# A change to a kernel

A Trainium2 kernel in raw Bass. Each change is traced through the code before it is run; then its result is given, and at the end why.

## The inputs

The reference program's inputs, by name, type and shape:

~~~text
x: float32 [32, 64, 512]
ctx_4096: float32 [32, 64, 512]
L0_xattn_Wq: float32 [64, 64]
L0_xattn_bq: float32 [64]
L0_xattn_Wk: float32 [64, 64]
L0_xattn_bk: float32 [64]
L0_xattn_Wv: float32 [64, 64]
L0_xattn_bv: float32 [64]
L0_xattn_Wo: float32 [64, 64]
L0_xattn_bo: float32 [64]
L0_ffn_W_gate: float32 [512, 8]
L0_ffn_b_gate: float32 [8]
L0_ffn_W_e: float32 [8, 512, 512]
L0_ffn_b_e: float32 [8, 512]
L1_xattn_Wq: float32 [512, 512]
L1_xattn_Wk: float32 [512, 128]
L1_xattn_Wv: float32 [512, 128]
L1_xattn_Wo: float32 [512, 512]
L1_ffn_w_gate: float32 [1376, 512]
L1_ffn_b_gate: float32 [1376]
L1_ffn_w_up: float32 [1376, 512]
L1_ffn_b_up: float32 [1376]
L1_ffn_w_down: float32 [512, 1376]
L1_ffn_b_down: float32 [512]
~~~

## The kernel

This version passes the check below. Parts that the changes do not touch are left out, as marked.

~~~python
import concourse.bass as bass
from concourse import mybir
from contextlib import ExitStack
F32 = mybir.dt.float32
F32R = mybir.dt.float32r
BF16 = mybir.dt.bfloat16
I32 = mybir.dt.int32
U32 = mybir.dt.uint32
ALU = mybir.AluOpType
ACT = mybir.ActivationFunctionType
AX = mybir.AxisListType
P = 128
BATCH, SEQ, DIM = 32, 64, 512
TILES = BATCH * SEQ // P
KD = DIM // P
# ... lines 16 to 19 left out
EXPERTS = 8
EW = KD * DIM
REGION = BATCH * SEQ + P
BLOCKS = 2 * TILES + EXPERTS - 1
KVH, GROUP, HD = 8, 4, 16
# ... lines 25 to 27 left out
TG = 4
def after(eng, *counts, tick):
    for n, (sem, value) in enumerate(counts):
        if not isinstance(value, int):
            eng.wait_ge(sem, value)
            if n == len(counts) - 1 or eng.engine == mybir.EngineType.SP:
                eng.sem_inc(tick, 1)
        elif value > 0:
            eng.wait_ge(sem, value)
def slot_full(t, par):
    return 16 * (t // 2 + 1) if isinstance(t, int) else t * 8 + (16 - 8 * par)
def upto(t, tiles):
    return min(t, tiles) if isinstance(t, int) else t
def pipelined(eng, tiles, stages):
    last_lag = max(lag for _, lag in stages)
    first = last_lag + 2 + last_lag % 2
    until = first + (tiles - first) // 2 * 2
    def peeled(s):
        for stage, lag in stages:
            if 0 <= s - lag < tiles:
                stage(s - lag, (s - lag) % 2)
    for s in range(first):
        peeled(s)
    with eng.Fori(first // 2, until // 2) as i:
        for odd in range(2):
            for stage, lag in stages:
                stage(2 * i + (odd - lag), (odd - lag) % 2)
    for s in range(until, tiles + last_lag):
        peeled(s)
class Ctx:
# ... lines 58 to 60 left out
    def sb(self, name, shape, dt=F32):
        return self.stack.enter_context(self.nc.sbuf_tensor(self.prefix + name, shape, dt))
    def pb(self, name):
        return self.stack.enter_context(self.nc.psum_tensor(self.prefix + name, [P, 512], F32))
# ... lines 65 to 72 left out
                first = 0
                for n in range(1, len(numbers) + 1):
                    if n == len(numbers) or numbers[n] != numbers[n - 1] + 1:
                        pool.sem_clear(range(numbers[first], numbers[n - 1] + 1))
                        first = n
def block_diagonal(ap):
    return ap[0:64, 0:64], ap[64:128, 64:128]
def layer0_phase(nc, shared, a):
    with ExitStack() as stack:
        c = Ctx(nc, stack, "a_")
        sb, pb, sem = c.sb, c.pb, c.sem
        wq, wk, wv, wo = (sb(n, [P, P]) for n in ("wq", "wk", "wv", "wo"))
        bq, bk = sb("bq", [P, 2, 64]), sb("bk", [P, 2, 64])
        bv, bo = sb("bv", [P, 1]), sb("bo", [P, 1])
        wg, bg = sb("wg", [P, KD, EXPERTS]), sb("bg", [P, EXPERTS])
        ident = sb("ident", [P, P])
        ctx_in, x_in, x_res, xn, xn2 = (sb(n, [P, 2, DIM]) for n in ("ctx_in", "x_in", "x_res", "xn", "xn2"))
        qT, kT, score, probT, attn, xT = (sb(n, [P, 2, DIM]) for n in ("qT", "kT", "score", "probT", "attn", "xT"))
        minus_half = sb("minus_half", [P, 1])
        v = sb("v", [P, 2, H0, LH + 1])
        wstage = sb("wstage", [P, 2, 1024])
        stats, mv, rstd = sb("stats", [P, 2, 6]), sb("mv", [P, 2, 2]), sb("rstd", [P, 2, 2])
# ... lines 95 to 107 stand in the diff
        counts, nblk, start, end = sb("counts", [P, 8]), sb("nblk", [P, 8]), sb("start", [P, 8]), sb("end", [P, 8])
        over, lower = sb("over", [P, 8, 16]), sb("lower", [P, 8, 8])
        blk, passed, bstart = sb("blk", [P, BLOCKS]), sb("passed", [P, BLOCKS, 8]), sb("bstart", [P, BLOCKS])
        bexp, table = sb("bexp", [P, BLOCKS]), sb("table", [P, 2, BLOCKS])
        padf, padi, shift = sb("padf", [P, 8]), sb("padi", [P, 8], I32), sb("shift", [P, 8])
# ... lines 113 to 119 stand in the diff
        ctx_loaded = [sem(f"ctx_loaded{i}") for i in range(2)]
        x_loaded = [sem(f"x_loaded{i}") for i in range(2)]
        res_loaded = [sem(f"res_loaded{i}") for i in range(2)]
        w_loaded = [sem(f"w_loaded{i}") for i in range(2)]
        x1_stored = [sem(f"x1_stored{i}") for i in range(2)]
        scattered = [sem(f"scattered{i}") for i in range(2)]
        w_hi, w_lo = sem("w_hi"), sem("w_lo")
        k_made, k_kept, q_made, q_kept = sem("k_made"), sem("k_kept"), sem("q_made"), sem("q_kept")
        v_made, v_kept, s_made, s_shifted, exp_done = sem("v_made"), sem("v_kept"), sem("s_made"), sem("s_shifted"), sem("exp_done")
        pt_made, pt_kept, o_made, o_kept = sem("pt_made"), sem("pt_kept"), sem("o_made"), sem("o_kept")
        y_made, x1_ready, xn_ready, xn2_ready = sem("y_made"), sem("x1_ready"), sem("xn_ready"), sem("xn2_ready")
        xt_made, xt_kept, l_made, both_ready = sem("xt_made"), sem("xt_kept"), sem("l_made"), sem("both_ready")
        r_made, at_ready, count_made, pad_ready, padded = sem("r_made"), sem("at_ready"), sem("count_made"), sem("pad_ready"), sem("padded")
        norm_step, norm2_step, max_step, sum_step = sem("norm_step"), sem("norm2_step"), sem("max_step"), sem("sum_step")
        mv_ready, mv2_ready, rs_step, rs2_step, rs_ready, rs2_ready = (sem(n) for n in ("mv_ready", "mv2_ready", "rs_step", "rs2_step", "rs_ready", "rs2_ready"))
        choose_step, place_step, table_step = sem("choose_step"), sem("place_step"), sem("table_step")
        sp_tick, act_tick, pool_tick, pe_tick, dve_tick = (sem(e + "_tick") for e in ("sp", "act", "pool", "pe", "dve"))
        stack.callback(c.clear)
        block = stack.enter_context(nc.Block())
        x_v = a["x"].rearrange("(t b) s d -> t (b s) d", b=2)
        c_v = a["ctx"].rearrange("(t b) s d -> t (b s) d", b=2)
        w_v = a["W_e"].rearrange("e (k p) h -> p (e k) h", p=P)
        loaded_consts = [0]
        @block.sync
        def _(sp):
# ... lines 145 to 148 left out
            for buf, w in ((wk, "Wk"), (wv, "Wv"), (wq, "Wq"), (wo, "Wo")):
                for part in block_diagonal(buf):
                    const(part, a[w])
            for buf, b in ((bk, "bk"), (bq, "bq")):
                for half in range(2):
                    const(buf[:, half, :], a[b].partition_broadcast(P))
            for buf, b in ((bv, "bv"), (bo, "bo")):
                for half in range(2):
                    const(buf[64 * half:64 * half + 64, :], a[b].rearrange("(p a) -> p a", a=1))
            const(bg[:, :], a["b_gate"].partition_broadcast(P))
            const(wg[:, :, :], a["W_gate"].rearrange("(k p) e -> p k e", p=P))
            def load_ctx(t, p):
                after(sp, (v_made, t - 1), tick=sp_tick)
                sp.dma_start(ctx_in[:, p, :], c_v[t, :, :]).then_inc(ctx_loaded[p], 16)
            def load_x(t, p):
                after(sp, (xn_ready, t - 1), tick=sp_tick)
                sp.dma_start(x_in[:, p, :], x_v[t, :, :]).then_inc(x_loaded[p], 16)
            def load_weights(t, p):
                after(sp, (w_lo, t - 1), tick=sp_tick)
                sp.dma_start(wstage[:, p, :].rearrange("p (k h) -> p k h", k=2), w_v[:, bass.ds(2 * t, 2), :]).then_inc(w_loaded[p], 16)
            def load_residual(t, p):
                after(sp, (xn2_ready, t - 1), (x1_stored[p], slot_full(t, p) - 16), tick=sp_tick)
                sp.dma_start(x_res[:, p, :], x_v[t, :, :]).then_inc(res_loaded[p], 16)
# ... lines 172 to 178 stand in the diff
                sp.dma_start(shared["xs"][bass.ds(row, P), :], zero_rows[:, :]).then_inc(padded, 16)
            sp.wait_ge(padded, 16 * EXPERTS)
            for i in range(2):
                sp.wait_ge(x1_stored[i], 8 * TILES)
        @block.gpsimd
        def _(pool):
            for buf in (wk, wv, wq, wo):
                pool.memset(buf[:, :], 0.0).then_inc(zeroed, 1)
            pool.memset(v[:, :, :, LH:LH + 1], 1.0).then_inc(made_const, 1)
            pool.memset(zero_rows[:, :], 0.0).then_inc(made_const, 1)
# ... lines 189 to 195 stand in the diff
            pool.memset(minus_half[:, :], -0.5).then_inc(made_const, 1)
            pool.memset(ident[:, :], 0.0).then_inc(ident0, 1)
            pool.memset(before[:, :], 1.0).then_inc(ident0, 1)
            pool.memset(below[:, :, :], 1.0).then_inc(ident0, 1)
            pool.wait_ge(ident0, 3)
            pool.affine_select(out=ident[:, :], in_=ident[:, :], compare_op=ALU.not_equal, fill=1.0,
                               base=0, pattern=[[-1, P]], channel_multiplier=1).then_inc(made_const, 1)
            pool.affine_select(out=before[:, :], in_=before[:, :], compare_op=ALU.is_ge, fill=0.0,
                               base=-1, pattern=[[1, P]], channel_multiplier=-1).then_inc(made_const, 1)
            pool.affine_select(out=below[:, :, :], in_=below[:, :, :], compare_op=ALU.is_ge, fill=0.0,
                               base=-1, pattern=[[1, 8], [-1, 8]], channel_multiplier=0).then_inc(made_const, 1)
            def inverse_deviation(t, m, r, step, done):
                pool.tensor_scalar(m[:, 1:2], m[:, 1:2], EPS, None, ALU.add).then_inc(step, 1)
                after(pool, (step, 2 * t + 1), tick=pool_tick)
                pool.tensor_tensor(r[:, 0:1], m[:, 1:2], minus_half[:, :], ALU.pow).then_inc(step, 1)
                after(pool, (step, 2 * t + 2), tick=pool_tick)
                pool.tensor_scalar(r[:, 1:2], m[:, 0:1], -1.0, r[:, 0:1], ALU.mult, ALU.mult).then_inc(done, 1)
            def scale_x(t, p):
                after(pool, (mv_ready, t + 1), (xn_ready, t - 1), tick=pool_tick)
                inverse_deviation(t, mv[:, p, :], rstd[:, p, :], rs_step, rs_ready)
            def scale_x1(t, p):
                after(pool, (mv2_ready, t + 1), (xn2_ready, t - 1), tick=pool_tick)
                inverse_deviation(t, mv2[:, p, :], rstd2[:, p, :], rs2_step, rs2_ready)
            def low_part(t, p):
                after(pool, (w_hi, t + 1), tick=pool_tick)
                dst = bass.ds(1024 * t, 1024)
                pool.tensor_tensor(shared["w_lo"][:, dst], wstage[:, p, :], shared["w_hi"][:, dst].bitcast(F32), ALU.subtract).then_inc(w_lo, 1)
            def scatter(t, p):
                after(pool, (at_ready, t + 1), tick=pool_tick)
# ... lines 225 to 231 stand in the diff
        def _(act):
            act.wait_ge(consts_loaded, loaded_consts[0])
            act.wait_ge(made_const, N_CONST)
            def keep_v(t, p):
                after(act, (v_made, t + 1), (o_made, t - 1), tick=act_tick)
                act.activation(v[:, p, :, 0:LH], pv[:, :].rearrange("p (h l) -> p h l", h=H0), ACT.Identity, bias=bv[:, 0:1]).then_inc(v_kept, 1)
            def norm_x(t, p):
                after(act, (rs_ready, t + 1), (q_made, t - 1), tick=act_tick)
                act.activation(xn[:, p, :], x_in[:, p, :], ACT.Identity, scale=rstd[:, p, 0:1], bias=rstd[:, p, 1:2]).then_inc(xn_ready, 1)
            def norm_x1(t, p):
                after(act, (rs2_ready, t + 1), (xt_made, t - 1), (scattered[p], 2 * slot_full(t, p) - 32), tick=act_tick)
                act.activation(xn2[:, p, :], x_res[:, p, :], ACT.Identity, scale=rstd2[:, p, 0:1], bias=rstd2[:, p, 1:2]).then_inc(xn2_ready, 1)
            def exponent(t, p):
                after(act, (s_shifted, t + 1), tick=act_tick)
                act.activation(score[:, p, :], score[:, p, :], ACT.Exp, scale=SCALE0).then_inc(exp_done, 1)
            def keep_probT(t, p):
                after(act, (pt_made, t + 1), (o_made, t - 1), tick=act_tick)
                act.activation(probT[:, p, :], pt[:, :], ACT.Copy).then_inc(pt_kept, 1)
            def keep_xT(t, p):
                after(act, (xt_made, t + 1), (l_made, t - 1), tick=act_tick)
                act.activation(xT[:, p, :], pt[:, :], ACT.Copy).then_inc(xt_kept, 1)
# ... lines 253 to 278 stand in the diff
                            rows, cols = slice(64 * r, 64 * r + 64), slice(P * j + 64 * b, P * j + 64 * b + 64)
                            mm = pe.matmul(ps[rows, cols], qT[rows, p, cols], kT[rows, p, cols], start=True, stop=True)
                mm.then_inc(s_made, 1)
            def transpose_probs(t, p):
                after(pe, (exp_done, t + 1), (xt_kept, t - 1), tick=pe_tick)
                for j in range(4):
                    mm = pe.transpose(pt[:, P * j:P * j + P], score[:, p, P * j:P * j + P], ident[:, :])
                mm.then_inc(pt_made, 1)
            def make_attn(t, p):
                after(pe, (pt_kept, t + 1), (v_kept, t + 1), (o_kept, t), tick=pe_tick)
                for h in range(H0):
                    for b in range(2):
                        rows = slice(64 * b, 64 * b + 64)
                        mm = pe.matmul(po[rows, h // 4, 65 * (h % 4):65 * (h % 4) + 65], probT[rows, p, 64 * h:64 * h + 64],
# ... lines 293 to 299 stand in the diff
                for j in range(4):
# ... lines 301 to 389 stand in the diff
                ins.then_inc(table_step, 1)
                dve.wait_ge(table_step, steps[0])
            def spread(ap, rows):
                return ap.rearrange("p (x e) -> p x e", x=1).to_broadcast([P, rows, 8])
# ... lines 394 to 400 stand in the diff
            then(dve.tensor_reduce(nblk[:, :], over[:, :, :], AX.X, ALU.add))
            then(dve.tensor_tensor(lower[:, :, :], below[:, :, :], spread(nblk[:, :], 8), ALU.mult))
            then(dve.tensor_reduce(start[:, :], lower[:, :, :], AX.X, ALU.add))
            then(dve.tensor_tensor(end[:, :], start[:, :], nblk[:, :], ALU.add))
            then(dve.tensor_scalar(shared["last"][:, :], end[:, 7:8], -1.0, None, ALU.add))
            then(dve.tensor_scalar(blk[:, :], blk[:, :], shared["last"][:, 0:1], None, ALU.min))
            then(dve.tensor_tensor(passed[:, :, :], each(blk[:, :], 8), spread(end[:, :], BLOCKS), ALU.is_ge))
            then(dve.tensor_reduce(bexp[:, :], passed[:, :, :], AX.X, ALU.add))
            then(dve.tensor_tensor(passed[:, :, :], passed[:, :, :], spread(nblk[:, :], BLOCKS), ALU.mult))
            then(dve.tensor_reduce(bstart[:, :], passed[:, :, :], AX.X, ALU.add))
            then(dve.tensor_tensor(bstart[:, :], blk[:, :], bstart[:, :], ALU.subtract))
            then(dve.tensor_scalar(bstart[:, :], bstart[:, :], float(P), None, ALU.mult))
            then(dve.scalar_tensor_tensor(table[:, 0, :], bexp[:, :], float(REGION), bstart[:, :], ALU.mult, ALU.add))
            then(dve.tensor_scalar(table[:, 1, :], bexp[:, :], float(DIM), None, ALU.mult))
            then(dve.tensor_copy(shared["table"][:, :, :], table[:, :, :]))
            then(dve.scalar_tensor_tensor(shift[:, :], start[:, :], float(P), region_at[:, :], ALU.mult, ALU.subtract))
            then(dve.tensor_tensor(moved[:, :, :], hot_kept[:, :, :, :].rearrange("p t k e -> p (t k) e"), spread(shift[:, :], 2 * TILES), ALU.mult))
            then(dve.tensor_reduce(at_kept2[:, :], moved[:, :, :], AX.X, ALU.add))
            then(dve.tensor_tensor(at_kept2[:, :], at_kept2[:, :], at_kept[:, :, :].rearrange("p t k -> p (t k)"), ALU.add))
            then(dve.tensor_copy(shared["y_at"][:, :], at_kept2[:, :]))
def identity(pool, buf, zeroed, made):
    pool.memset(buf[:, :], 0.0).then_inc(zeroed, 1)
    pool.wait_ge(zeroed, 1)
    pool.affine_select(out=buf[:, :], in_=buf[:, :], compare_op=ALU.not_equal, fill=1.0,
                       base=0, pattern=[[-1, P]], channel_multiplier=1).then_inc(made, 1)
def expert_phase(nc, shared, b_e):
    with ExitStack() as stack:
        c = Ctx(nc, stack, "b_")
        sb, pb, sem = c.sb, c.pb, c.sem
        bias, ident = sb("bias", [P, EXPERTS * DIM]), sb("ident", [P, P])
        rows, biased, result = sb("rows", [P, 2, DIM]), sb("biased", [P, 2, DIM]), sb("result", [P, 2, DIM])
        rowsT_hi, rowsT_lo = sb("rowsT_hi", [P, 2, DIM], F32R), sb("rowsT_lo", [P, 2, DIM], F32R)
        pt, py = [pb(f"pt{i}") for i in range(2)], [pb(f"py{i}") for i in range(2)]
# ... lines 434 to 437 left out
        sp_tick, act_tick, pe_tick, dve_tick = (sem(e + "_tick") for e in ("sp", "act", "pe", "dve"))
# ... lines 439 to 443 left out
        def _(sp):
            def load(b, p):
                row = sp.value_load(table[0:1, 0, bass.ds(b, 1)], min_val=0, max_val=EXPERTS * REGION - P)
                after(sp, (t_made, b - 1), tick=sp_tick)
                sp.dma_start(rows[:, p, :], shared["xs"][bass.ds(row, P), :]).then_inc(rows_loaded[p], 16)
# ... lines 449 to 460 left out
        def _(pe):
            pe.wait_ge(ident_made, 1)
            def transpose_rows(b, p):
                after(pe, (rows_loaded[p], slot_full(b, p)), (lo_kept, b - 1), tick=pe_tick)
                for k in range(KD):
                    mm = pe.transpose(pt[p][:, P * k:P * k + P], rows[:, p, P * k:P * k + P], ident[:, :])
                mm.then_inc(t_made, 1)
            def multiply(b, p):
                at = pe.value_load(table[0:1, 1, bass.ds(b, 1)], min_val=0, max_val=(EXPERTS - 1) * DIM)
                after(pe, (hi_kept, b + 1), (lo_kept, b + 1), (biased_made, b - 1), tick=pe_tick)
                for k in range(KD):
# ... lines 472 to 475 left out
                    mm = pe.matmul(py[p][:, :], lo, w_hi[:, cols], start=False, stop=k == KD - 1)
                mm.then_inc(y_made, 1)
            pipelined(pe, BLOCKS, [(transpose_rows, 0), (multiply, 1)])
        @block.scalar
        def _(act):
            def keep_high(b, p):
                after(act, (t_made, b + 1), (y_made, b - 1), tick=act_tick)
                act.activation(rowsT_hi[:, p, :], pt[p][:, :], ACT.Copy).then_inc(hi_kept, 1)
# ... lines 484 to 488 left out
        def _(dve):
            dve.wait_ge(bias_loaded, 16)
            def keep_low(b, p):
                after(dve, (hi_kept, b + 1), (y_made, b - 1), tick=dve_tick)
                dve.tensor_tensor(rowsT_lo[:, p, :], pt[p][:, :], rowsT_hi[:, p, :].bitcast(F32), ALU.subtract).then_inc(lo_kept, 1)
            def add_bias(b, p):
                at = dve.value_load(table[0:1, 1, bass.ds(b, 1)], min_val=0, max_val=(EXPERTS - 1) * DIM)
                after(dve, (y_made, b + 1), (result_made, b - 1), tick=dve_tick)
                dve.tensor_tensor(biased[:, p, :], py[p][:, :], bias[:, bass.ds(at, DIM)], ALU.add).then_inc(biased_made, 1)
            pipelined(dve, BLOCKS, [(keep_low, 0), (add_bias, 1)])
GUC = 2 * KD * INTER // TILES
def layer1_phase(nc, shared, a):
    with ExitStack() as stack:
        c = Ctx(nc, stack, "c_")
        sb, pb, sem = c.sb, c.pb, c.sem
        proj_hi, proj_lo = sb("proj_hi", [P, 2, KD * DIM], F32R), sb("proj_lo", [P, 2, KD * DIM], F32R)
        wk, wv = sb("wk", [P, KD, P]), sb("wv", [P, KD, P])
        ident, minus_half, own_head = sb("ident", [P, P]), sb("minus_half", [P, 1]), sb("own_head", [P, KVH])
        stage = sb("stage", [P, 2, 1024])
        x_in, x_out, xn, qT, attn, ctxT = (sb(n, [P, 2, DIM]) for n in ("x_in", "x_out", "xn", "qT", "attn", "ctxT"))
        y_in, y_at = sb("y_in", [P, 2, 2, DIM]), sb("y_at", [P, 2, 2], I32)
        xT_hi, xT_lo, aT_hi, aT_lo = (sb(n, [P, 2, DIM], F32R) for n in ("xT_hi", "xT_lo", "aT_hi", "aT_lo"))
        kT, keys, values = sb("kT", [P, 2, P]), sb("keys", [P, 2, 2, DIM]), sb("values", [P, 2, 2, 4, 2, HD + 1])
        score, probT = sb("score", [P, 2, DIM]), sb("probT", [P, 2, DIM])
        smax, rsum = sb("smax", [P, 2, KVH]), sb("rsum", [P, 2, 2, KVH, 1])
        stats, mv, rstd = sb("stats", [P, 2, 6]), sb("mv", [P, 2, 2]), sb("rstd", [P, 2, 2])
        n_out, stats3, mv3, rstd3 = sb("n_out", [P, 2, DIM]), sb("stats3", [P, 2, 6]), sb("mv3", [P, 2, 2]), sb("rstd3", [P, 2, 2])
        ps, pt, po = ([pb(f"{n}{i}") for i in range(2)] for n in ("ps", "pt", "po"))
# ... lines 517 to 527 left out
        x1_loaded, ctx_loaded, y_loaded, gu_loaded, x2_stored, x2_loaded, x3_stored = (
            [sem(f"{n}{i}") for i in range(2)] for n in ("x1_loaded", "ctx_loaded", "y_loaded", "gu_loaded", "x2_stored", "x2_loaded", "x3_stored"))
        sp_tick, act_tick, pool_tick, pe_tick, dve_tick = (sem(e + "_tick") for e in ("sp", "act", "pool", "pe", "dve"))
# ... lines 531 to 536 left out
        def _(sp):
            for n in range(4):
# ... lines 539 to 542 left out
                if n == 1:
                    sp.dma_start(wk[:, :, :], a["Wk"].rearrange("(k p) n -> p k n", p=P)).then_inc(weights_loaded, 16)
                    sp.dma_start(wv[:, :, :], a["Wv"].rearrange("(k p) n -> p k n", p=P)).then_inc(weights_loaded, 16)
            def load_x1(t, p):
                after(sp, (xn_ready, t - 1), (x2_stored[p], slot_full(t, p) - 16), tick=sp_tick)
                sp.dma_start(x_in[:, p, :], shared["x1"][t, :, :]).then_inc(x1_loaded[p], 16)
            def load_ctx(t, p):
                after(sp, (kv_made, t - 1), tick=sp_tick)
                sp.dma_start(ctxT[:, p, :], a["ctxT"][t, :, :]).then_inc(ctx_loaded[p], 16)
# ... lines 552 to 556 left out
            def store_x2(t, p):
                after(sp, (x2_ready, t + 1), tick=sp_tick)
                sp.dma_start(shared["x2"][t, :, :], x_in[:, p, :]).then_inc(x2_stored[p], 16)
# ... lines 560 to 569 left out
            for i in range(2):
                sp.wait_ge(n_stored[i], 8 * TILES)
                sp.wait_ge(x3_stored[i], 8 * TILES)
        @block.gpsimd
        def _(pool):
# ... lines 575 to 583 left out
            pool.affine_select(out=ident[:, :], in_=ident[:, :], compare_op=ALU.not_equal, fill=1.0,
                               base=0, pattern=[[-1, P]], channel_multiplier=1).then_inc(const_made, 1)
            pool.affine_select(out=own_head[:, :], in_=own_head[:, :], compare_op=ALU.is_ge, fill=0.0,
                               base=0, pattern=[[-HD, KVH]], channel_multiplier=1).then_inc(zeroed, 1)
            pool.wait_ge(zeroed, 4)
            pool.affine_select(out=own_head[:, :], in_=own_head[:, :], compare_op=ALU.is_ge, fill=0.0,
                               base=HD - 1, pattern=[[HD, KVH]], channel_multiplier=-1).then_inc(const_made, 1)
# ... lines 591 to 598 left out
            def add_first(t, p):
                after(pool, (x1_loaded[p], slot_full(t, p)), (y_loaded[p], 2 * slot_full(t, p)), tick=pool_tick)
                pool.tensor_tensor(x_in[:, p, :], x_in[:, p, :], y_in[:, p, 0, :], ALU.add).then_inc(x2_added, 1)
            def inverse_deviation(t, m, r, step, done):
                pool.tensor_scalar(m[:, 1:2], m[:, 1:2], EPS, None, ALU.add).then_inc(step, 1)
                after(pool, (step, 2 * t + 1), tick=pool_tick)
                pool.tensor_tensor(r[:, 0:1], m[:, 1:2], minus_half[:, :], ALU.pow).then_inc(step, 1)
                after(pool, (step, 2 * t + 2), tick=pool_tick)
                pool.tensor_scalar(r[:, 1:2], m[:, 0:1], -1.0, r[:, 0:1], ALU.mult, ALU.mult).then_inc(done, 1)
# ... lines 608 to 613 left out
            def spread_keys(t, p):
                after(pool, (kt_kept, t + 1), (s_made, 4 * t - 4), tick=pool_tick)
                for b in range(2):
                    pool.tensor_tensor(keys[:, p, b, :].rearrange("p (h e) -> p h e", h=KVH),
                                       kT[:, p, 64 * b:64 * b + 64].rearrange("p (x e) -> p x e", x=1).to_broadcast([P, KVH, 64]),
                                       own_head[:, :].rearrange("p (h x) -> p h x", x=1).to_broadcast([P, KVH, 64]), ALU.mult).then_inc(keys_ready, 1)
            def low_part(t, p):
                after(pool, (gu_hi, t + 1), tick=pool_tick)
                dst = bass.ds(GUC * t, GUC)
                pool.tensor_tensor(shared["gu_lo"][:, dst], stage[:, p, 0:GUC], shared["gu_hi"][:, dst].bitcast(F32), ALU.subtract).then_inc(gu_lo, 1)
            pipelined(pool, TILES, [(gather, 0), (add_first, 1), (low_part, 2), (scale_x2, 1), (scale_x3, 4), (spread_keys, 2)])
        @block.scalar
        def _(act):
# ... lines 627 to 629 left out
            def keep_kT(t, p):
                after(act, (kv_made, t + 1), (keys_ready, 2 * t - 2), tick=act_tick)
                act.activation(kT[:, p, :], pg[:, 0:P], ACT.Copy).then_inc(kt_kept, 1)
            def norm_x(t, p):
                after(act, (rs_ready, t + 1), (xt_made, t - 1), tick=act_tick)
                act.activation(xn[:, p, :], x_in[:, p, :], ACT.Identity, scale=rstd[:, p, 0:1], bias=rstd[:, p, 1:2]).then_inc(xn_ready, 1)
# ... lines 636 to 641 left out
            def keep_q(t, p):
                after(act, (q_made, t + 1), (s_made, 4 * t - 4), tick=act_tick)
                act.activation(qT[:, p, :].rearrange("p (b g q) -> p g b q", b=2, g=GROUP),
                               ph[:, :].rearrange("p (g b q) -> p g b q", g=GROUP, b=2), ACT.Copy).then_inc(q_kept, 1)
            def exponent(i):
                def stage_(t, p):
                    after(act, (s_shifted, 4 * t + i + 1), tick=act_tick)
                    act.activation(score[:, i % 2, :], score[:, i % 2, :], ACT.Exp, scale=SCALE1).then_inc(exp_done, 1)
                return stage_
            def keep_probT(i):
                def stage_(t, p):
                    after(act, (pt_made, 4 * t + i + 1), (o_made, 4 * t + i - 1), tick=act_tick)
                    act.activation(probT[:, i % 2, :], pt[i % 2][:, :], ACT.Copy).then_inc(pt_kept, 1)
# ... lines 655 to 659 left out
            def high_part(t, p):
# ... lines 661 to 666 left out
        def _(pe):
# ... lines 668 to 670 left out
            def transpose_x(t, p):
                after(pe, (xn_ready, t + 1), (kt_kept, t + 1), (v_kept, 4 * t + 4), tick=pe_tick)
                for k in range(KD):
                    mm = pe.transpose(pg[:, P * k:P * k + P], xn[:, p, P * k:P * k + P], ident[:, :])
                mm.then_inc(xt_made, 1)
            def make_q(t, p):
                after(pe, (xhi_kept, t + 1), (xlo_kept, t + 1), (x3_ready, t - 1), tick=pe_tick)
                for g in range(GROUP):
                    out = ph[:, P * g:P * g + P]
                    for k in range(KD):
# ... lines 681 to 683 left out
                        mm = pe.matmul(out, proj_lo[:, 0, cols], xT_hi[:, p, xs], start=False, stop=k == KD - 1)
                mm.then_inc(q_made, 1)
            def make_kv(t, p):
                after(pe, (ctx_loaded[p], slot_full(t, p)), (alo_kept, t - 1), tick=pe_tick)
                rows = ctxT[:, p, :].rearrange("p (k n) -> p k n", k=KD)
                for k in range(KD):
                    pe.matmul(pg[:, 0:P], wk[:, k, :], rows[:, k, :], start=k == 0, stop=k == KD - 1)
                for k in range(KD):
                    mm = pe.matmul(pg[:, P:2 * P], rows[:, k, :], wv[:, k, :], start=k == 0, stop=k == KD - 1)
                mm.then_inc(kv_made, 1)
            def scores(i):
                def stage_(t, p):
                    after(pe, (q_kept, t + 1), (keys_ready, 2 * t + 2), (s_shifted, 4 * t + i - 1), tick=pe_tick)
                    pe.matmul(ps[i % 2][:, :], qT[:, p, P * i:P * i + P], keys[:, p, i // 2, :], start=True, stop=True).then_inc(s_made, 1)
                return stage_
            def transpose_probs(i):
                def stage_(t, p):
                    after(pe, (exp_done, 4 * t + i + 1), (pt_kept, 4 * t + i - 1), tick=pe_tick)
                    for j in range(4):
                        mm = pe.transpose(pt[i % 2][:, P * j:P * j + P], score[:, i % 2, P * j:P * j + P], ident[:, :])
                    mm.then_inc(pt_made, 1)
                return stage_
            def attend(i):
                def stage_(t, p):
                    b = i // 2
                    after(pe, (pt_kept, 4 * t + i + 1), (o_kept, 2 * t + b - 1), tick=pe_tick)
                    for j in range(4):
                        at = 136 * (i % 2) + 34 * j
                        mm = pe.matmul(po[b][:, at:at + 34], probT[:, i % 2, P * j:P * j + P],
                                       values[:, p, b, j, :, :].rearrange("p r d -> p (r d)"), start=True, stop=True)
                    mm.then_inc(o_made, 1)
                return stage_
            def transpose_attn(t, p):
                after(pe, (o_kept, 2 * t + 2), (xlo_kept, upto(t + 2, TILES)), tick=pe_tick)
                for i in range(4):
                    mm = pe.transpose(pg[:, P * i:P * i + P], attn[:, p, P * i:P * i + P], ident[:, :])
                mm.then_inc(at_made, 1)
            def project(t, p):
# ... lines 722 to 728 left out
                mm.then_inc(w_made, 1)
# ... lines 730 to 733 left out
        def _(dve):
            dve.wait_ge(const_made, N_CONST)
            for n in range(4):
                dve.wait_ge(proj_hi_made, n + 1)
                cols = slice(1024 * (n % 2), 1024 * (n % 2) + 1024)
                dve.tensor_tensor(proj_lo[:, n // 2, cols], stage[:, n % 2, :], proj_hi[:, n // 2, cols].bitcast(F32), ALU.subtract).then_inc(proj_lo_made, 1)
            def add_second(t, p):
                after(dve, (x2_added, t + 1), (rs_ready, t - 1), tick=dve_tick)
                dve.tensor_tensor(x_in[:, p, :], x_in[:, p, :], y_in[:, p, 1, :], ALU.add).then_inc(x2_ready, 1)
                after(dve, (x2_ready, t + 1), tick=dve_tick)
                dve.bn_stats(stats[:, p, :], x_in[:, p, :]).then_inc(stat_step, 1)
                after(dve, (stat_step, t + 1), tick=dve_tick)
                dve.bn_aggr(mv[:, p, :], stats[:, p, :]).then_inc(mv_ready, 1)
            def keep_low_x(t, p):
                after(dve, (xhi_kept, t + 1), (q_made, t - 1), tick=dve_tick)
                dve.tensor_tensor(xT_lo[:, p, :], pg[:, :], xT_hi[:, p, :].bitcast(F32), ALU.subtract).then_inc(xlo_kept, 1)
# ... lines 750 to 755 left out
            def shift_scores(i):
                def stage_(t, p):
# ... lines 758 to 760 left out
                    dve.tensor_reduce(smax[:, i % 2, :], rows, AX.X, ALU.max).then_inc(max_step, 1)
                    after(dve, (max_step, n + 1), (pt_made, n - 1), tick=dve_tick)
                    peak = smax[:, i % 2, :].rearrange("p (h x) -> p h x", x=1).to_broadcast([P, KVH, 64])
                    dve.tensor_tensor(score[:, i % 2, :].rearrange("p (h e) -> p h e", h=KVH), rows, peak, ALU.subtract).then_inc(s_shifted, 1)
                return stage_
            def keep_attn(b):
                def stage_(t, p):
# ... lines 768 to 770 left out
                    dve.reciprocal(rsum[:, b, :, :, :], heads[:, :, :, HD:HD + 1]).then_inc(sum_step, 1)
                    after(dve, (sum_step, n + 1), (at_made, t - 1), tick=dve_tick)
                    dve.tensor_tensor(attn[:, p, 256 * b:256 * b + 256].rearrange("p (c h d) -> p c h d", c=2, h=KVH), heads[:, :, :, 0:HD],
                                      rsum[:, b, :, :, :].to_broadcast([P, 2, KVH, HD]), ALU.mult).then_inc(o_kept, 1)
                return stage_
            def keep_low_attn(t, p):
                after(dve, (ahi_kept, t + 1), (w_made, t - 1), tick=dve_tick)
                order = "p (g b q) -> p b g q"
                dve.tensor_tensor(aT_lo[:, p, :].rearrange(order, g=GROUP, b=2), pg[:, :].rearrange("p (b g q) -> p b g q", b=2, g=GROUP),
                                  aT_hi[:, p, :].bitcast(F32).rearrange(order, g=GROUP, b=2), ALU.subtract).then_inc(alo_kept, 1)
# ... lines 781 to 789 left out
def ffn_phase(nc, shared, a, out):
    TOK, GROUPS, LAST = TG * P, TILES // TG, NI - 1
    with ExitStack() as stack:
        c = Ctx(nc, stack, "d_")
        sb, pb, sem = c.sb, c.pb, c.sem
# ... lines 795 to 797 left out
        stage, n_in, x_res = sb("stage", [P, 2, DIM]), sb("n_in", [P, TG, DIM]), sb("x_res", [P, TG, DIM])
# ... lines 799 to 810 left out
        sp_tick, act_tick, pool_tick, pe_tick, dve_tick = (sem(e + "_tick") for e in ("sp", "act", "pool", "pe", "dve"))
# ... lines 812 to 990 left out
def build(nc, a, out, phases=4):
    with ExitStack() as stack:
        def sb(name, shape, dt=F32):
            return stack.enter_context(nc.sbuf_tensor(name, shape, dt))
# ... lines 995 to 1003 left out
        with ExitStack() as moe:
            shared["w_hi"] = moe.enter_context(nc.sbuf_tensor("expert_w_hi", [P, EXPERTS * EW], F32R))
# ... lines 1006 to 1031 left out
    both = np.stack([a.pop("L1_ffn_w_gate"), a.pop("L1_ffn_w_up")])
# ... lines 1033 to 1049 left out
~~~

## The check

Each version is built for the chip and then run in the instruction-level simulator with its race detector on. The run must end, and the outputs must be finite and agree with the reference within bounds. A version can fail by a data race, a semaphore race, a deadlock, NaN or inf, wrong values, a read of memory that it has not written, or a refusal by the build. The simulator fills memory that was never written with NaN and refuses most reads of bytes that still belong to an earlier tile.

## Change 1, to the kernel above

~~~diff
--- before.py
+++ after.py
@@ -95,13 +95,13 @@
         stats2, mv2, rstd2 = sb("stats2", [P, 2, 6]), sb("mv2", [P, 2, 2]), sb("rstd2", [P, 2, 2])
         smax = sb("smax", [P, 2, 8])
         rsum = sb("rsum", [P, 2, 2, 4, 1])
-        logit, peak8, turn = sb("logit", [P, 2, 8]), sb("peak8", [P, 2, 2]), sb("turn", [P, 2, 8])
+        logit, top8, chosen = sb("logit", [P, 2, 8]), sb("top8", [P, 2, 8]), sb("chosen", [P, 2, 8], U32)
         both, rank = sb("both", [P, 2, 8], BF16), sb("rank", [P, 2, 8])
         picked = sb("picked", [P, 2, 2, 8])
         ati = sb("ati", [P, 2, 2], I32)
         seen = sb("seen", [P, 8])
         seenb = sb("seenb", [P, 8], BF16)
-        from_last, region_at = sb("from_last", [P, 8]), sb("region_at", [P, 8])
+        expert_no, region_at = sb("expert_no", [P, 8]), sb("region_at", [P, 8])
         before, ones = sb("before", [P, P], BF16), sb("ones", [P, P], BF16)
         zero_rows = sb("zero_rows", [P, DIM])
         k128, below = sb("k128", [P, 8, 16]), sb("below", [P, 8, 8])
@@ -113,7 +113,7 @@
         at_kept2 = sb("at_kept2", [P, 2 * TILES])
         moved = sb("moved", [P, TILES * 2, 8])
         at_kept, hot_kept = sb("at_kept", [P, TILES, 2]), sb("hot_kept", [P, TILES, 2, 8])
-        pk, pq, pv, ps, pt, py = (pb(n) for n in ("pk", "pq", "pv", "ps", "pt", "py"))
+        pkq, pv, ps, pt, py, pr = (pb(n) for n in ("pkq", "pv", "ps", "pt", "py", "pr"))
         po = stack.enter_context(nc.psum_tensor("a_po", [P, 2, 512], F32))
         N_CONST = 13
         consts_loaded, zeroed, ident0, made_const = sem("consts_loaded"), sem("zeroed"), sem("ident0"), sem("made_const")
@@ -172,7 +172,7 @@
             def store_x1(t, p):
                 after(sp, (x1_ready, t + 1), tick=sp_tick)
                 sp.dma_start(shared["x1"][t, :, :], x_res[:, p, :]).then_inc(x1_stored[p], 16)
-            pipelined(sp, TILES, [(load_x, 0), (load_ctx, 1), (load_weights, 1), (store_x1, 5), (load_residual, 3)])
+            pipelined(sp, TILES, [(load_x, 0), (load_ctx, 0), (load_weights, 1), (store_x1, 5), (load_residual, 3)])
             sp.wait_ge(pad_ready, 1)
             for e in range(EXPERTS):
                 row = sp.value_load(padi[0:1, e:e + 1], min_val=0, max_val=EXPERTS * REGION - P)
@@ -189,7 +189,7 @@
             pool.memset(ones[:, :], 1.0).then_inc(made_const, 1)
             pool.memset(seenb[:, :], 0.0).then_inc(made_const, 1)
             pool.memset(seen[:, :], 0.0).then_inc(made_const, 1)
-            for buf, pattern, base in ((from_last, [[-1, 8]], 8), (region_at, [[REGION, 8]], 0),
+            for buf, pattern, base in ((expert_no, [[1, 8]], 0), (region_at, [[REGION, 8]], 0),
                                        (k128, [[0, 8], [P, 16]], 0), (blk, [[1, BLOCKS]], 0)):
                 pool.iota(buf[:], pattern, base=base, channel_multiplier=0,
                           allow_small_or_imprecise_dtypes=True).then_inc(made_const, 1)
@@ -225,7 +225,7 @@
                 for k in range(2):
                     pool.indirect_dma_start(out=shared["xs"], out_offset=bass.IndirectOffsetOnAxis(ap=ati[:, p, k:k + 1], axis=0),
                                             in_=xn2[:, p, :], in_offset=None).then_inc(scattered[p], 16)
-            pipelined(pool, TILES, [(scale_x, 0), (scale_x1, 3), (scatter, 4), (low_part, 2)])
+            pipelined(pool, TILES, [(scatter, 5), (scale_x1, 3), (scale_x, 0), (low_part, 2)])
             for i in range(2):
                 pool.wait_ge(scattered[i], 16 * TILES)
         @block.scalar
@@ -253,26 +253,26 @@
             def high_part(t, p):
                 after(act, (w_loaded[p], slot_full(t, p)), tick=act_tick)
                 act.activation(shared["w_hi"][:, bass.ds(1024 * t, 1024)], wstage[:, p, :], ACT.Copy).then_inc(w_hi, 1)
-            pipelined(act, TILES, [(keep_v, 1), (keep_probT, 2), (norm_x1, 3), (exponent, 1), (norm_x, 0), (keep_xT, 3), (high_part, 1)])
+            pipelined(act, TILES, [(keep_xT, 4), (keep_probT, 2), (keep_v, 1), (high_part, 1), (norm_x1, 3), (exponent, 1), (norm_x, 0)])
         @block.tensor
         def _(pe):
             pe.wait_ge(consts_loaded, loaded_consts[0])
             pe.wait_ge(made_const, N_CONST)
             def make_k(t, p):
-                after(pe, (ctx_loaded[p], slot_full(t, p)), (k_kept, t), tick=pe_tick)
+                after(pe, (ctx_loaded[p], slot_full(t, p)), (q_kept, t), tick=pe_tick)
                 for j in range(4):
-                    mm = pe.matmul(pk[:, P * j:P * j + P], ctx_in[:, p, P * j:P * j + P], wk[:, :], start=True, stop=True)
+                    mm = pe.matmul(pkq[:, P * j:P * j + P], ctx_in[:, p, P * j:P * j + P], wk[:, :], start=True, stop=True)
                 mm.then_inc(k_made, 1)
             def make_v(t, p):
                 after(pe, (v_kept, t), tick=pe_tick)
                 pe.matmul(pv[:, :], wv[:, :], ctx_in[:, p, :], start=True, stop=True).then_inc(v_made, 1)
             def make_q(t, p):
-                after(pe, (xn_ready, t + 1), (q_kept, t), tick=pe_tick)
+                after(pe, (xn_ready, t + 1), (k_kept, t + 1), tick=pe_tick)
                 for j in range(4):
-                    mm = pe.matmul(pq[:, P * j:P * j + P], xn[:, p, P * j:P * j + P], wq[:, :], start=True, stop=True)
+                    mm = pe.matmul(pkq[:, P * j:P * j + P], xn[:, p, P * j:P * j + P], wq[:, :], start=True, stop=True)
                 mm.then_inc(q_made, 1)
             def make_scores(t, p):
-                after(pe, (q_kept, t + 1), (k_kept, t + 1), (s_shifted, t), tick=pe_tick)
+                after(pe, (q_kept, t + 1), (s_shifted, t), tick=pe_tick)
                 for j in range(4):
                     for b in range(2):
                         for r in range(2):
@@ -293,7 +293,7 @@
                                        v[rows, p, h, :], start=True, stop=True)
                 mm.then_inc(o_made, 1)
             def project(t, p):
-                after(pe, (o_kept, t + 1), (both_ready, t), tick=pe_tick)
+                after(pe, (o_kept, t + 1), (x1_ready, t), tick=pe_tick)
                 pe.matmul(py[:, :], wo[:, :], attn[:, p, :], start=True, stop=True).then_inc(y_made, 1)
             def transpose_x(t, p):
                 after(pe, (xn2_ready, t + 1), (pt_kept, upto(t + 2, TILES)), tick=pe_tick)
@@ -301,89 +301,95 @@
                     mm = pe.transpose(pt[:, P * j:P * j + P], xn2[:, p, P * j:P * j + P], ident[:, :])
                 mm.then_inc(xt_made, 1)
             def make_logits(t, p):
-                after(pe, (xt_kept, t + 1), (at_ready, t), tick=pe_tick)
+                after(pe, (xt_kept, t + 1), (place_step, 5 * t - 4), tick=pe_tick)
                 for j in range(4):
-                    mm = pe.matmul(py[:, 0:8], xT[:, p, P * j:P * j + P], wg[:, j, :], start=j == 0, stop=j == 3)
+                    mm = pe.matmul(pr[:, 0:8], xT[:, p, P * j:P * j + P], wg[:, j, :], start=j == 0, stop=j == 3)
                 mm.then_inc(l_made, 1)
             def make_rank(t, p):
-                after(pe, (both_ready, t + 1), (at_ready, t), (x1_ready, upto(t + 2, TILES)), tick=pe_tick)
-                pe.matmul(py[:, 0:8], before[:, :], both[:, p, :], start=True, stop=False)
-                pe.matmul(py[:, 0:8], ones[:, :], seenb[:, :], start=False, stop=True).then_inc(r_made, 1)
-            pipelined(pe, TILES, [(make_k, 1), (make_v, 1), (make_q, 1), (project, 3), (transpose_probs, 2),
-                                  (make_scores, 1), (make_rank, 4), (transpose_x, 3), (make_attn, 2), (make_logits, 3)])
+                after(pe, (both_ready, t + 1), (place_step, 5 * t - 2), tick=pe_tick)
+                pe.matmul(pr[:, 0:8], before[:, :], both[:, p, :], start=True, stop=False)
+                pe.matmul(pr[:, 0:8], ones[:, :], seenb[:, :], start=False, stop=True).then_inc(r_made, 1)
+            pipelined(pe, TILES, [(transpose_x, 4), (make_q, 1), (project, 3), (make_rank, 5), (make_logits, 4), (transpose_probs, 2), (make_v, 1),
+                                  (make_scores, 1), (make_attn, 2), (make_k, 0)])
             pe.wait_ge(at_ready, TILES)
-            pe.matmul(py[:, 0:8], ones[:, :], seenb[:, :], start=True, stop=True).then_inc(count_made, 1)
+            pe.matmul(pr[:, 0:8], ones[:, :], seenb[:, :], start=True, stop=True).then_inc(count_made, 1)
         @block.vector
         def _(dve):
             dve.wait_ge(consts_loaded, loaded_consts[0])
             dve.wait_ge(made_const, N_CONST)
-            def statistics(t, x, st, m, step, done):
-                dve.bn_stats(st, x).then_inc(step, 1)
-                after(dve, (step, t + 1), tick=dve_tick)
-                dve.bn_aggr(m, st).then_inc(done, 1)
-            def norm_x(t, p):
-                after(dve, (x_loaded[p], slot_full(t, p)), (rs_ready, t - 1), tick=dve_tick)
-                statistics(t, x_in[:, p, :], stats[:, p, :], mv[:, p, :], norm_step, mv_ready)
+            def sum_x(t, p):
+                after(dve, (x_loaded[p], slot_full(t, p)), tick=dve_tick)
+                dve.bn_stats(stats[:, p, :], x_in[:, p, :]).then_inc(norm_step, 1)
+            def average_x(t, p):
+                after(dve, (norm_step, t + 1), (rs_ready, t - 1), tick=dve_tick)
+                dve.bn_aggr(mv[:, p, :], stats[:, p, :]).then_inc(mv_ready, 1)
             def by_chunk(ap):
                 return ap.rearrange("p (j o) -> p j o", j=4)
             def keep_k(t, p):
                 after(dve, (k_made, t + 1), (s_made, t - 1), tick=dve_tick)
-                dve.tensor_tensor(by_chunk(kT[:, p, :]), by_chunk(pk[:, :]), bk4, ALU.add).then_inc(k_kept, 1)
+                dve.tensor_tensor(by_chunk(kT[:, p, :]), by_chunk(pkq[:, :]), bk4, ALU.add).then_inc(k_kept, 1)
             def keep_q(t, p):
                 after(dve, (q_made, t + 1), (s_made, t - 1), tick=dve_tick)
-                dve.tensor_tensor(by_chunk(qT[:, p, :]), by_chunk(pq[:, :]), bq4, ALU.add).then_inc(q_kept, 1)
+                dve.tensor_tensor(by_chunk(qT[:, p, :]), by_chunk(pkq[:, :]), bq4, ALU.add).then_inc(q_kept, 1)
             bk4, bq4 = (b[:, :, :].rearrange("p (x a) o -> p x (a o)", x=1).to_broadcast([P, 4, P]) for b in (bk, bq))
+            def max_scores(t, p):
+                after(dve, (s_made, t + 1), tick=dve_tick)
+                dve.tensor_reduce(smax[:, p, :], ps[:, :].rearrange("p (g e) -> p g e", g=8), AX.X, ALU.max).then_inc(max_step, 1)
             def shift_scores(t, p):
-                after(dve, (s_made, t + 1), tick=dve_tick)
-                rows = ps[:, :].rearrange("p (g e) -> p g e", g=8)
-                dve.tensor_reduce(smax[:, p, :], rows, AX.X, ALU.max).then_inc(max_step, 1)
                 after(dve, (pt_made, t - 1), (max_step, t + 1), tick=dve_tick)
                 peak = smax[:, p, :].rearrange("p (g x) -> p g x", x=1).to_broadcast([P, 8, 64])
-                dve.tensor_tensor(score[:, p, :].rearrange("p (g e) -> p g e", g=8), rows, peak, ALU.subtract).then_inc(s_shifted, 1)
+                dve.tensor_tensor(score[:, p, :].rearrange("p (g e) -> p g e", g=8), ps[:, :].rearrange("p (g e) -> p g e", g=8), peak, ALU.subtract).then_inc(s_shifted, 1)
+            def heads():
+                return po[:, :, 0:260].rearrange("p b (h l) -> p b h l", h=4)
+            def invert_sums(t, p):
+                after(dve, (o_made, t + 1), tick=dve_tick)
+                dve.reciprocal(rsum[:, p, :, :], heads()[:, :, :, 64:65]).then_inc(sum_step, 1)
             def keep_attn(t, p):
-                after(dve, (o_made, t + 1), tick=dve_tick)
-                heads = po[:, :, 0:260].rearrange("p b (h l) -> p b h l", h=4)
-                dve.reciprocal(rsum[:, p, :, :], heads[:, :, :, 64:65]).then_inc(sum_step, 1)
                 after(dve, (y_made, t - 1), (sum_step, t + 1), tick=dve_tick)
-                dve.tensor_tensor(attn[:, p, :].rearrange("p (b h l) -> p b h l", b=2, h=4), heads[:, :, :, 0:64],
+                dve.tensor_tensor(attn[:, p, :].rearrange("p (b h l) -> p b h l", b=2, h=4), heads()[:, :, :, 0:64],
                                   rsum[:, p, :, :].to_broadcast([P, 2, 4, 64]), ALU.mult).then_inc(o_kept, 1)
             def add_residual(t, p):
                 after(dve, (y_made, t + 1), (res_loaded[p], slot_full(t, p)), tick=dve_tick)
                 dve.scalar_tensor_tensor(x_res[:, p, :], py[:, :], bo[:, 0:1], x_res[:, p, :], ALU.add, ALU.add).then_inc(x1_ready, 1)
-                after(dve, (x1_ready, t + 1), (rs2_ready, t - 1), tick=dve_tick)
-                statistics(t, x_res[:, p, :], stats2[:, p, :], mv2[:, p, :], norm2_step, mv2_ready)
-            def choose(t, p):
+            def sum_x1(t, p):
+                after(dve, (x1_ready, t + 1), tick=dve_tick)
+                dve.bn_stats(stats2[:, p, :], x_res[:, p, :]).then_inc(norm2_step, 1)
+            def average_x1(t, p):
+                after(dve, (norm2_step, t + 1), (rs2_ready, t - 1), tick=dve_tick)
+                dve.bn_aggr(mv2[:, p, :], stats2[:, p, :]).then_inc(mv2_ready, 1)
+            def add_gate_bias(t, p):
                 after(dve, (l_made, t + 1), tick=dve_tick)
-                base = t * CHOOSE_STEPS
-                dve.tensor_tensor(logit[:, p, :], py[:, 0:8], bg[:, :], ALU.add).then_inc(choose_step, 1)
-                for k in range(2):
-                    after(dve, (choose_step, base + 5 * k + 1), tick=dve_tick)
-                    dve.tensor_reduce(peak8[:, p, 0:1], logit[:, p, :], AX.X, ALU.max).then_inc(choose_step, 1)
-                    after(dve, (choose_step, base + 5 * k + 2), tick=dve_tick)
-                    dve.scalar_tensor_tensor(turn[:, p, :], logit[:, p, :], peak8[:, p, 0:1], from_last[:, :], ALU.is_ge, ALU.mult).then_inc(choose_step, 1)
-                    after(dve, (choose_step, base + 5 * k + 3), tick=dve_tick)
-                    dve.tensor_reduce(peak8[:, p, 1:2], turn[:, p, :], AX.X, ALU.max).then_inc(choose_step, 1)
-                    after(dve, (choose_step, base + 5 * k + 4), tick=dve_tick)
-                    dve.tensor_scalar(hot_kept[:, t, k, :], from_last[:, :], peak8[:, p, 1:2], None, ALU.is_equal).then_inc(choose_step, 1)
-                    after(dve, (choose_step, base + 5 * k + 5), tick=dve_tick)
-                    if k == 0:
-                        dve.scalar_tensor_tensor(logit[:, p, :], hot_kept[:, t, 0, :], -3.0e38, logit[:, p, :], ALU.mult, ALU.add).then_inc(choose_step, 1)
+                dve.tensor_tensor(logit[:, p, :], pr[:, 0:8], bg[:, :], ALU.add).then_inc(choose_step, 1)
+            def sort_logits(t, p):
+                after(dve, (choose_step, 4 * t + 1), tick=dve_tick)
+                dve.max(top8[:, p, :], logit[:, p, :]).then_inc(choose_step, 1)
+            def find_experts(t, p):
+                after(dve, (choose_step, 4 * t + 2), tick=dve_tick)
+                dve.max_index(chosen[:, p, :], top8[:, p, :], logit[:, p, :]).then_inc(choose_step, 1)
+            def mark_experts(t, p):
+                after(dve, (choose_step, 4 * t + 3), tick=dve_tick)
+                dve.tensor_tensor(hot_kept[:, t, :, :], chosen[:, p, 0:2].rearrange("p (k x) -> p k x", x=1).to_broadcast([P, 2, 8]),
+                                  expert_no[:, :].rearrange("p (x e) -> p x e", x=1).to_broadcast([P, 2, 8]), ALU.is_equal).then_inc(choose_step, 1)
+            def add_marks(t, p):
+                after(dve, (choose_step, 4 * t + 4), (r_made, t), tick=dve_tick)
                 dve.tensor_tensor(both[:, p, :], hot_kept[:, t, 0, :], hot_kept[:, t, 1, :], ALU.add).then_inc(both_ready, 1)
-            def place(t, p):
+            def add_region(t, p):
                 after(dve, (r_made, t + 1), tick=dve_tick)
-                base = t * PLACE_STEPS
-                dve.tensor_tensor(rank[:, p, :], py[:, 0:8], region_at[:, :], ALU.add).then_inc(place_step, 1)
+                dve.tensor_tensor(rank[:, p, :], pr[:, 0:8], region_at[:, :], ALU.add).then_inc(place_step, 1)
                 dve.tensor_tensor(seen[:, :], seen[:, :], both[:, p, :], ALU.add).then_inc(place_step, 1)
-                after(dve, (place_step, base + 2), tick=dve_tick)
+            def pick_ranks(t, p):
+                after(dve, (place_step, 5 * t + 2), tick=dve_tick)
                 dve.tensor_copy(seenb[:, :], seen[:, :]).then_inc(place_step, 1)
                 dve.tensor_tensor(picked[:, p, :, :], hot_kept[:, t, :, :], rank[:, p, :].rearrange("p (x e) -> p x e", x=1).to_broadcast([P, 2, 8]), ALU.mult).then_inc(place_step, 1)
-                after(dve, (place_step, base + 4), tick=dve_tick)
+            def sum_ranks(t, p):
+                after(dve, (place_step, 5 * t + 4), tick=dve_tick)
                 dve.tensor_reduce(at_kept[:, t, :], picked[:, p, :, :], AX.X, ALU.add).then_inc(place_step, 1)
-                after(dve, (place_step, base + 5), (scattered[p], 2 * slot_full(t, p) - 32), tick=dve_tick)
+            def round_ranks(t, p):
+                after(dve, (place_step, 5 * t + 5), (scattered[p], 2 * slot_full(t, p) - 32), tick=dve_tick)
                 dve.tensor_copy(ati[:, p, :], at_kept[:, t, :]).then_inc(at_ready, 1)
-            CHOOSE_STEPS, PLACE_STEPS = 10, 5
-            pipelined(dve, TILES, [(keep_k, 1), (keep_q, 1), (choose, 4), (add_residual, 3), (norm_x, 0),
-                                   (shift_scores, 1), (place, 4), (keep_attn, 2)])
+            pipelined(dve, TILES, [(keep_q, 1), (add_region, 5), (add_residual, 3), (pick_ranks, 5), (sum_x1, 3), (add_gate_bias, 4),
+                                   (average_x1, 3), (sum_ranks, 5), (sum_x, 0), (sort_logits, 4), (average_x, 0), (round_ranks, 5), (max_scores, 1),
+                                   (find_experts, 4), (shift_scores, 1), (mark_experts, 4), (invert_sums, 2), (add_marks, 4), (keep_attn, 2), (keep_k, 0)])
             steps = [0]
             def then(ins):
                 steps[0] += 1
@@ -394,7 +400,7 @@
             def each(ap, n):
                 return ap.rearrange("p (e x) -> p e x", x=1).to_broadcast([P, ap.shape[1], n])
             dve.wait_ge(count_made, 1)
-            then(dve.tensor_copy(counts[:, :], py[:, 0:8]))
+            then(dve.tensor_copy(counts[:, :], pr[:, 0:8]))
             then(dve.tensor_tensor(padf[:, :], counts[:, :], region_at[:, :], ALU.add))
             dve.tensor_copy(padi[:, :], padf[:, :]).then_inc(pad_ready, 1)
             then(dve.tensor_tensor(over[:, :, :], each(counts[:, :], 16), k128[:, :, :], ALU.is_gt))
~~~

### Trace

1. The hunks, in order.
   - Buffers: `peak8` and `turn` go. `top8` [P,2,8] F32 and `chosen` [P,2,8] U32 arrive, and `from_last` becomes `expert_no`.
   - PSUM: `pk` and `pq` merge into `pkq`, and `pr` is new.
   - SP: `load_ctx` moves from lag 1 to 0.
   - Pool: the iota is now 0..7. `scatter` moves to lag 5 and goes first.
   - ACT: new order, with `keep_xT` at lag 4.
   - PE: waits of `make_k`, `make_q`, `make_scores`, `project`, `make_logits` and `make_rank` change. Gate and rank products go to `pr`. Lags and order change.
   - DVE: stages are split. The choice uses `max` and `max_index`. Lags and order change.
   - Tail: the counts come from `pr`.

2. Space. Banks: six `pb` plus `a_po` with two make eight, the same as before and exactly the PSUM size. SBUF: the old trio took 64+16+64 bytes and the new one takes 64+64+64, so growth is 48 bytes. No total is needed.

3. Constants. Does `N_CONST = 13` still hold? v, zero_rows, ones, seenb and seen make 5, four iotas make 9, minus_half 10, and three affine_selects 13. It matches.

4. Loop bounds. PE, DVE, Pool and SP have last lag 5: first = 5+2+1 = 8, until = 16, Fori 4..8, then steps 16 to 20. ACT has last lag 4: first = 6, until = 16, then steps 16 to 19. The smallest dynamic t at lag 5 is 3, so `5 * t - 2` is 13, and `5 * t - 4` at lag 4 (t=4) is 16. No negative register wait appears. First is even, so parity `(odd - lag) % 2` agrees with t.

5. `pkq`. In PE step s, `make_q(s-1)` comes early and `make_k(s)` last, so the bank sequence is k0, q0, k1, q1. `make_q(0)` waits `k_kept` >= 1, so keep_k(0) has read. `make_k(1)` waits `q_kept` >= 1. Tile 9: q waits k_kept 10, and k(10) waits q_kept 10. Tile 15: q waits 16. Both directions are closed. `make_scores` lost its `k_kept` wait, but `make_q(t)` ahead of it on PE already waited `(k_kept, t + 1)`.

6. `ctx_in`. Could `load_ctx(t)` overwrite a slot still read? It waits `v_made` >= t-1, so make_v(t-2) is complete. make_k(t-2) was issued one step earlier, and the Trainium skill's TensorE page states that matmuls complete in program order. `make_v(t)` has no load wait, but make_k(t) ahead of it has.

7. `pt`. Step s issues `transpose_x(s-4)`, then `transpose_probs(s-2)`. Before transpose_x(t), the last write is probs(t+1) from the step before, and the wait is `pt_kept` >= t+2: 2 for t=0, 13 for t=11, 16 for t=14. For t=15 `upto` keeps the wait at 16, and the last write is transpose_x(14), whose read make_logits(14) has already waited for with `xt_kept` >= 15. For t >= 2, before probs(t) the last write is transpose_x(t-2), covered by `xt_kept` >= t-1. Both close.

8. `pr`. Sequence: logits0, rank0, logits1, rank1.
   - logits(t) must follow the read in add_region(t-1). That read is the first `place_step` increment of tile t-1, value 5(t-1)+1 = 5t-4, the waited value exactly. t=1 gives 1, t=15 gives 71.
   - rank(t) must follow add_gate_bias(t), implied by `both_ready` >= t+1 through the `choose_step` chain. It also needs the new `seenb`, the third increment of tile t-1: 5t-2.
   - The final count waits `at_ready` 16, after every read. `py` now has only project and add_residual, and `x1_ready` >= t closes it.

9. Counters. `choose_step` gets 4 per tile: gate bias, max, max_index, mark. The waits 4t+1 to 4t+4 fit. `place_step` gets 2+2+1 = 5, and the waits 5t+2, 5t+4, 5t+5 fit. Each counter has DVE as sole incrementer, and one tile's increments all fall in one step, so can another tile's increment satisfy a wait early? Tile t's stages finish before tile t+1's begin, so no.

10. Split statistics. `sum_x(t)` lost its `rs_ready` wait, so could it overwrite `stats[p]` before bn_aggr(t-2) reads it? It waits x_loaded for t, whose load waited `xn_ready` >= t-1, which follows rs_ready and mv_ready of t-2. `stats2` closes alike through res_loaded and xn2_ready. `mv` is guarded in average_x by `rs_ready` t-1, `mv2` by `rs2_ready` t-1.

11. Other two-slot buffers. `smax[p]`: max_scores(t) waits s_made t+1, and those scores waited `s_shifted` t. `rsum[p]`: o_made t+1 followed `o_kept` t. `both[p]`: add_marks waits `r_made` t, and DVE's own read two tiles back was covered by a place_step wait. `logit`, `top8` and `chosen` were last read before waits choose_step 4(t-2)+3 and +4. `ati[p]`: scattered >= 32*(t//2), both scatters of t-2. `xn2[p]`: norm_x1 has the same scatter wait and `xt_made` t-1.

12. `seen` and `seenb`. add_region(t) rewrites seen after pick_ranks(t-1)'s copy, waited through 5(t-1)+4. pick_ranks(t) writes seenb after r_made t+1, so rank(t) has read it. rank and seen get a wait at 5t+2 before use.

13. The new choice. `max` reads 8 floats and yields eight in descending order, and `max_index` reads both after 4t+2. `chosen[:, p, 0:2]` and `expert_no` both broadcast to [P,2,8] and match `hot_kept[:, t, :, :]`. U32 against F32: the VectorE page says integer operands are converted and exact below 2^24, and indices run 0 to 7. All operands are SBUF at partition 0. Equal logits could matter, and the Trainium skill does not say how repeats are indexed. An exact tie for the leading pair in fp32 gate sums is unlikely.

14. Deadlock, step s. Same-step edges:
    - keep_xT(s-4) needs transpose_x(s-4), first on PE, whose needs are from step s-1.
    - add_region(s-5) needs rank(s-5), needing both_ready from s-1, and is preceded by keep_q(s-1), which needs make_q(s-1).
    - logits(s-4) needs keep_xT and add_region, both now free.
    - probs(s-2) needs keep_xT, and keep_probT follows.
    - scores needs keep_q. attn needs keep_probT. make_k needs keep_q.
    - add_gate_bias needs logits. round_ranks(s-5) needs the scatter of tile s-7.
    - Pool scatter(s-5) needs round_ranks, then scale_x1(s-3) needs average_x1(s-3). Neither waits on Pool's same step.
    - norm_x1(s-3) on ACT needs scale_x1 and scatter(s-5), both free. exponent needs shift_scores, free.
    - norm_x needs scale_x, which needs average_x.
    - keep_k(s), last on DVE, needs make_k(s), last on PE. make_k needs only keep_q of that step and the load.

    No edge returns.

15. SP in step s: load_x needs norm_x(s-2). load_ctx needs make_v(s-2). store_x1(s-5) needs add_residual(s-5), and load_residual(s-3) needs that store, issued just before it. It is free. In the drain, step 20 holds rank(15) and place stages, and scatter(15) follows. `scattered` reaches 16*16 = 256 each, as awaited.

16. Weighing. Every shared bank and slot examined has an exact wait, and the within-step graph has no cycle. The riskiest new access is logits(t) writing `pr` while add_region(t-1) may still read, closed by `(place_step, 5 * t - 4)`. What remains is the behaviour of `max_index` and the mixed dtype compare. The forecast is a pass.

Verdict before the run: it passes the check (chance of passing: 88 in 100).

### Result

The version passed the check.

## Why change 1 passed

A near version deadlocked:

~~~text
DeadlockException: Deadlock detected!
simulate(): machine quiescent with 22 timeline(s) still parked — deadlock:
  Core 0: PE waits for DVE, DVE waits for PE.
  The program has branches, so an instruction said to be still to come may never run.
  Core 0: PE is stuck at I-1160 (Matmult, kernel.py:306): a_at_ready (Sem140) is 0 and must be >= 1. DVE I-1857 (TensorCopy, kernel.py:389) would add 1, but comes 8 instructions after I-1843, where DVE is stuck; 9 more instructions would add to it.
[cut]
~~~

From that version to this one:

~~~diff
--- before.py
+++ after.py
@@ -302,10 +302,10 @@
                 mm.then_inc(xt_made, 1)
             def make_logits(t, p):
-                after(pe, (xt_kept, t + 1), (at_ready, t), tick=pe_tick)
+                after(pe, (xt_kept, t + 1), (place_step, 5 * t - 4), tick=pe_tick)
                 for j in range(4):
                     mm = pe.matmul(pr[:, 0:8], xT[:, p, P * j:P * j + P], wg[:, j, :], start=j == 0, stop=j == 3)
                 mm.then_inc(l_made, 1)
             def make_rank(t, p):
-                after(pe, (both_ready, t + 1), (at_ready, t), tick=pe_tick)
+                after(pe, (both_ready, t + 1), (place_step, 5 * t - 2), tick=pe_tick)
                 pe.matmul(pr[:, 0:8], before[:, :], both[:, p, :], start=True, stop=False)
                 pe.matmul(pr[:, 0:8], ones[:, :], seenb[:, :], start=False, stop=True).then_inc(r_made, 1)
~~~

The riskiest place is the reuse of bank `pr` between `make_logits(t)` and `add_region(t-1)`.

**Orders in one step s.** PE issues `make_rank(s-5)`, then `make_logits(s-4)`. DVE issues `add_region(s-5)`, later `add_gate_bias(s-4)`, and only after that `round_ranks(s-5)`.

**Near version.** `make_logits` waited for `(at_ready, t)`. At s = 5 that is tile 1 waiting for `round_ranks(0)`. On DVE that stage stands behind `add_gate_bias(1)`, which waits for `l_made` 2 from the very matmul that is blocked. The message fits: PE is stuck at a Matmult with `a_at_ready` 0 against 1, and the TensorCopy that would add 1 is I-1857, 8 instructions after I-1843, where DVE is stuck. I-1843 is likely `add_gate_bias(1)`; its stage is not named.

**This version.** It waits for `(place_step, 5 * t - 4)`, which is 1 for t = 1. That is the first increment of `add_region(0)`, the last read of `pr` before the overwrite, and it precedes `add_gate_bias(1)` on DVE. The bank stays protected and the cycle is gone.

**Rank.** `make_rank` waits for `5 * t - 2`, the copy into `seenb` of tile t-1, issued one step earlier.

The deciding rule comes from the code: a wait must not need a stage queued behind the consumer of the waiter's own result.

The trace in hindsight. The forecast was right. Step 8 decided the safety of the bank: 5(t-1)+1 = 5t-4, giving 1 at t = 1 and 71 at t = 15, and 5(t-1)+3 = 5t-2 for `seenb`. Step 14 decided liveness with "logits(s-4) needs keep_xT and add_region, both now free". Step 16 described the `pr` wait as race protection; the near run shows that its exact value also prevents a deadlock. The pass settles, for the simulator and this test's data, the open doubt of steps 13 and 16 about `max_index` and the U32 against F32 compare. How repeated logits are indexed stays open, as does any run on a chip (not run).

To carry over. When stages of a software pipeline are split and reordered, check for each wait that its increment is queued before the stage that consumes the waiter's result. A bank-reuse wait should name the last read of the bank, not the end of the whole chain, where that end is queued behind the stage that consumes the waiter's result.
